# A change to a kernel

A Trainium2 kernel in raw Bass. Each change is traced through the code before it is run; then its result is given, and at the end why.

## The inputs

From the reference program:

~~~python
kernel_name = 'mk_adaln_d2_jaxref_r8_20d611'
~~~

The reference program's inputs, by name, type and shape:

~~~text
L0_attn_x: float32 [8, 256, 256]
L0_attn_Wq: float32 [256, 256]
L0_attn_Wk: float32 [256, 64]
L0_attn_Wv: float32 [256, 64]
L0_attn_Wo: float32 [256, 256]
L0_ffn_W1: float32 [1024, 256]
L0_ffn_W2: float32 [256, 1024]
L0_ffn_W3: float32 [1024, 256]
L0_c: float32 [8, 256]
L0_wmod: float32 [256, 1536]
L1_attn_Wq: float32 [256, 2048]
L1_attn_bq: float32 [2048]
L1_attn_Wk: float32 [256, 128]
L1_attn_bk: float32 [128]
L1_attn_Wv: float32 [256, 128]
L1_attn_bv: float32 [128]
L1_attn_Wo: float32 [2048, 256]
L1_attn_bo: float32 [256]
L1_ffn_gate_w: float32 [16, 256]
L1_ffn_w13: float32 [16, 352, 256]
L1_ffn_w2: float32 [16, 256, 176]
L1_ffn_sw13: float32 [704, 256]
L1_ffn_sw2: float32 [256, 352]
L1_c: float32 [8, 256]
L1_wmod: float32 [256, 1536]
~~~

## The kernel

This version passes the check below. Parts that the changes do not touch are left out, as marked.

~~~python
from contextlib import ExitStack
import concourse.bass as bass
from concourse import mybir
import numpy as np
F32 = mybir.dt.float32
F32R = mybir.dt.float32r
BF16 = mybir.dt.bfloat16
ALU = mybir.AluOpType
ACT = mybir.ActivationFunctionType
AX = mybir.AxisListType
P = 128
NB = 8
T = 256
D = 256
KC = D // P
TT = T // P
KV = 8
REP = 4
DH = 8
HID = 1024
HT = HID // P
EXP = 16
# ... lines 23 to 26 left out
MT = (MOE + P - 1) // P
HEADS1 = 16
# ... lines 29 to 32 left out
EARLY = 8
BF16_ONE = 0x3f80
NC = EXP + 1
C_ID, C_HAD, C_MASK, C_COS, C_SIN = 0, P, 2 * P, 3 * P, 3 * P + T
C_ONES = C_SIN + T
C_ALL = C_ONES + 1
S_Q = C_ALL
S_K = S_Q + REP * 2 * P
S_ALL = S_K + 2 * 2 * P
# ... lines 42 to 76 left out
def spread(ap, axis, n):
    shape = list(ap.shape)
    shape[axis] = n
    return ap.to_broadcast(shape)
def wait(eng, sem, b, per, n):
    v = b * per + n
    if isinstance(v, int) and v <= 0:
        return
    eng.wait_ge(sem, v)
# ... lines 86 to 93 stand in the diff
    def __call__(self, eng, ins, hold=True):
# ... lines 95 to 101 stand in the diff
    with ctx:
        def sb(name, shape, dt=F32):
            return ctx.enter_context(nc.sbuf_tensor(name, shape, dt))
        def sem(name):
            return ctx.enter_context(nc.semaphore(name))
        XA = sb("residual", [P, NB * TT, D])
        IDT = sb("ident", [P, P])
        ident = IDT[:, :]
        WK1 = sb("wk1", [P, KC, P])
        WV1 = sb("wv1", [P, KC, P])
        BC1 = sb("bias_kv1", [P, 2])
        WO1 = sb("wo1_summed", [P, D])
        BO1 = sb("bo1", [P, D])
        GW = sb("gate_w", [P, KC, EXP])
        CT = sb("cond_T", [P, 2, KC, NB])
        CS = sb("cond_silu", [P, 2, KC, NB])
        MODC = sb("mod_cols", [P, 2, NB, 8])
        MB_ = [sb("mod_b_attn", [P, 4]), sb("mod_b_ffn", [P, 4])]
        GB_ = [sb("gate_b_attn", [P, D]), sb("gate_b_ffn", [P, D])]
        IDB = sb("ident_bf16", [P, P], BF16)
# ... lines 122 to 143 left out
        TW = 4 * P + D
        SETUP = aliased("setup_area", [P, EARLY * 2 * TW])
        WHI_A = sb("moe_high_a", [P, EARLY, TW], F32R)
        RAW_A = aliased("moe_raw_a", [P, EARLY, TW])
        WLO_A = sb("moe_low_a", [P, EARLY, TW], F32R)
        WMOD = SETUP[:, 0:6144].rearrange("p (l k n) -> p l k n", l=2, k=KC)
        WO1RAW = SETUP[:, 0:4096].rearrange("p (h d) -> p h d", h=HEADS1)
        W2RAW = SETUP[:, 6144:8192].rearrange("p (a d) -> p a d", a=HT)
        W2PING = SETUP[:, 8192:10240].rearrange("p (a d) -> p a d", a=HT)
        SELQK = SETUP[:, 10240:10240 + S_ALL - S_Q]
# ... lines 154 to 156 left out
        CON = s0("constants", [P, C_ALL])
# ... lines 158 to 160 left out
        mask_b = s0("mask_bf16", [P, P], BF16)
        SELQ = s0("sel_q", [P, REP, 2, P], F32R)
        SELK = s0("sel_k", [P, 2, 2, P], F32R)
        WQ = s0("wq", [P, KC, 2, D])
        WK = s0("wk", [P, KC, 2, 64])
        WV = s0("wv", [P, KC, 64])
        WO = s0("wo", [P, KC, D])
        W13H = s0("w13_high", [P, KC, 2, HID], F32R)
        W13RAW = aliased("w13_raw", [P, KC, 2, HID])
        W13L = s0("w13_low", [P, KC, 2, HID], F32R)
        W2HI = s0("w2_hadamard_high", [P, HT, D], F32R)
# ... lines 172 to 178 left out
        VA = s0("v_aug", [P, TT, KV, 32])
# ... lines 180 to 182 left out
        PR = [s0("probs0", [P, 6 * T]), s0("probs1", [P, 6 * T])]
        MODR = PR[0][0:NB, :]
        GR = PR[1][0:NB, 0:2 * D].rearrange("b (s d) -> b s d", s=2)
        GT = PR[1][0:NB, 2 * D:4 * D].rearrange("b (s d) -> b s d", s=2)
        OS = s0("ctx_raw", [P, KV, T])
        W2F = OS
# ... lines 189 to 192 left out
        LATE = MT - EARLY
        LOTS = [0, 1, 3, 6, 10, 14, LATE]
# ... lines 195 to 197 left out
        SELC = sb("sel_expert", [3 * NC, MT * P], BF16)
# ... lines 199 to 217 left out
        def moe_tile(j, k, h, rows):
            hi, lo, n = (WHI_A, WLO_A, j) if j < EARLY else (WHI_B, WLO_B, j - EARLY)
            at = (2 * h + k) * P
# ... lines 221 to 224 left out
        PS = ctx.enter_context(nc.psum_tensor("psum", [P, 8, 512], F32))
        SPA = PS[:, 0:2, :].rearrange("p b n -> p (b n)")
        SPB = PS[:, 2, :]
        ring = [PS[:, i, :] for i in range(4)]
        OP = PS[:, 4, :]
# ... lines 230 to 235 stand in the diff
        B_NMT = ring[3]
        B_OT = (ring[1], ring[2], ring[3], OP)
        B_XNT, B_CTXT, B_WO = ring[0], ring[1], ring[2]
        CB = OP
        GUP1 = [PS[:, 5, :], PS[:, 6, :], PS[:, 3, :]]
        def bank1(j):
            last = MT - 1
# ... lines 243 to 258 stand in the diff
                "gate_in", "mv", "rstd", "xn", "xnT", "hT", "hT_split", "x_done")}
        L = [dict(attn=names(0, "a"), ffn=names(0, "f")), dict(attn=names(1, "a"), ffn=names(1, "f"))]
        s = {n: sem(n) for n in (
# ... lines 262 to 266 left out
            "gu1_ps", "cb_ps", "tanh1", "act1", "gated1", "hid1", "high1", "low1", "down1_used", "ffn1_read",
# ... lines 268 to 275 stand in the diff
        def xtile(b, tt):
            if isinstance(b, int):
                return XA[:, b * TT + tt, :]
# ... lines 279 to 307 left out
        def late_at(ia, jf, j):
# ... lines 309 to 311 left out
            if isinstance(jf, int) and jf == 0:
                n = 8 + j
            return n if n is not None and n < LATE else None
# ... lines 315 to 348 stand in the diff
                src = gate_rows[layer, b:b + 1, side, :] if isinstance(b, int) else \
                    gate_rows[layer, bass.ds(b, 1), side, :]
                sp.dma_start(GB_[side][:, :], spread(src, 0, P)).then_inc(n["gate_in"], 16)
            def turn0(ia, jf, nxt):
                if jf is not None:
# ... lines 354 to 359 stand in the diff
                            row = 3 * DH + hl
# ... lines 361 to 366 stand in the diff
                if prev is not None:
# ... lines 368 to 370 left out
            def store(b):
                wait(sp, L[1]["ffn"]["x_done"], b, 1, 1)
# ... lines 373 to 375 left out
            sp.wait_ge(L[0]["attn"]["x_done"], NB)
            sp.wait_ge(L[0]["ffn"]["x_done"], NB)
            for n, lot in enumerate(ld_late):
# ... lines 379 to 385 stand in the diff
        @block.gpsimd
        def _(po):
            n_ = [0]
            def step(ins):
                n_[0] += 1
# ... lines 391 to 397 stand in the diff
                st = norm_steps[layer, which]
                st.start(b)
                wait(po, m["mv"], b, 1, 1)
                wait(po, m["xn"], b, 1, 0)
                stand(po, turns["pool"])
                st(po, po.tensor_scalar(VE[side][:, :], MV[side][:, :, 1], EPS, None, ALU.add))
                po.tensor_tensor(RS[side][:, :], VE[side][:, :], HALF[:, :], ALU.pow).then_inc(m["rstd"], 1)
            def low_tile(j, b, per, high, low):
                i, _ = slot(j, per)
                wait(po, s[high], b, per, j + 1)
# ... lines 408 to 425 stand in the diff
                hi, raw, lo = (w[:, b, :] if isinstance(b, int) else
                               w[:, bass.ds(b, 1), :].rearrange("p a n -> p (a n)") for w in (WHI_A, RAW_A, WLO_A))
                if isinstance(b, int) and b == 0:
                    po.wait_ge(ld_early, 16)
                po.tensor_copy(hi, raw).then_inc(early_done, 1)
                wait(po, early_done, b, 2, 1)
                stand(po, turns["pool"])
                po.tensor_tensor(lo, raw, hi.bitcast(F32), ALU.subtract).then_inc(early_done, 1)
            def turn0(ia, jf, nxt):
# ... lines 435 to 437 left out
                if jf is not None:
                    norm(0, "ffn", jf)
                if ia is not None:
                    if isinstance(ia, int) and ia == 0:
# ... lines 442 to 448 stand in the diff
                        pb = PR[g % 2][:, 4 * T:6 * T].rearrange("p (r t) -> p r t", r=REP)
                        for n, pr in enumerate((pa, pb)):
                            wait(po, s["exp_done"], ia, 2 * KV, 2 * g + n + 1)
                            stand(po, turns["pool"])
                            po.affine_select(out=pr, in_=pr, compare_op=ALU.is_ge, fill=0.0, base=0,
                                             pattern=[[0, REP], [1, P]], channel_multiplier=-1).then_inc(s["masked"], 1)
                        if g in POOL0_CTX:
                            tile(POOL0_CTX[g])
                        if g == 4 and nxt is not None:
                            norm(0, "attn", nxt)
                    tile(7)
# ... lines 460 to 465 stand in the diff
                for j in range(MT - 1):
# ... lines 467 to 473 left out
                    if n is not None:
                        po.wait_ge(late_high, n + 1)
                        po.tensor_tensor(WLO_B[:, n, :], RAW_B[:, n, :], WHI_B[:, n, :].bitcast(F32), ALU.subtract)\
                            .then_inc(late_done, 1)
                if jf is not None:
                    low_tile(MT - 1, jf, MT, "high1", "low1")
# ... lines 480 to 490 stand in the diff
                nc.scalar.activation(HFH[:, :, :], HTT[1][:, :, :], ACT.Copy).then_inc(m["hT_split"], 1)
            def tanh0(b, j):
                wait(act, s["gu0_ps"], b, HT, j + 1)
                i, before = slot(j, HT)
                wait(act, s["low0"], b, HT, before + 1)
                nc.scalar.activation(HB[i][:, :], GUP[j % 2][:, 0:T], ACT.Tanh, scale=0.5).then_inc(s["tanh0"], 1)
            def high_tile(j, b, per, hid, used, high):
                wait(act, s[hid], b, per, j + 1)
                i, before = slot(j, per)
                wait(act, s[used], b, per, before + 1)
                nc.scalar.activation(HH[i][:, :], HB[i][:, :], ACT.Copy).then_inc(s[high], 1)
            def modulate(layer, which, b, bank):
                side = 0 if which == "attn" else 1
                m = L[layer][which]
                wait(act, mod_cols_in[layer][side], b, 1, 1)
                wait(act, m["xnT"], b, 1, 1)
                if which == "ffn":
                    wait(act, m["hT_split"], b, 2, 0)
                for k in range(KC):
                    ins = nc.scalar.activation(HTT[side][:, k, :], bank[:, k * T:(k + 1) * T], ACT.Identity,
                                               scale=MB_[side][:, 2 + k:3 + k], bias=MB_[side][:, k:k + 1])
                ins.then_inc(m["hT"], 1)
# ... lines 513 to 521 left out
            def turn0(ia, jf, nxt):
# ... lines 523 to 529 left out
                def evac_qst(m):
                    wait(act, s["qst_ps"], b, 4, m + 1)
                    half = slice(0, 2) if m % 2 == 0 else slice(2, 4)
                    nc.scalar.activation(QST[:, m // 2, half, :].rearrange("p r t -> p (r t)"), B_QST[m],
                                         ACT.Copy).then_inc(s["qst_act"], 1)
                def evac_nmT(c):
                    wait(act, s["nmT_ps"], b, 2, c + 1)
                    wait(act, rows_in[c], b, 32, 0)
                    nc.scalar.activation(NMT[:, c, :], B_NMT[0:32, 0:T], ACT.Copy).then_inc(s["nmT_done"], 1)
# ... lines 539 to 548 left out
                    split_hT(0, jf)
# ... lines 550 to 555 stand in the diff
                    high(0)
# ... lines 557 to 565 left out
                    if isinstance(b, int) and b == 0:
                        act.wait_ge(gates_stored, 32)
                        act.wait_ge(consts_ready, 1)
# ... lines 569 to 577 left out
                    if nxt is not None:
                        modulate(0, "attn", nxt, B_XNT)
                    tanh(7)
# ... lines 581 to 586 stand in the diff
                else:
                    tanh(0)
                    for j in range(1, HT):
# ... lines 590 to 596 stand in the diff
            def tanh1(b, j):
# ... lines 598 to 602 left out
            def chain(what, b):
# ... lines 604 to 607 left out
                if what == "kv":
                    wait(act, s["kv1_ps"], b, 1, 1)
                    nc.scalar.activation(KT1, ring[1][:, 0:T], ACT.Identity, bias=BC1[:, 0:1]).then_inc(s["kv1_done"], 1)
                    nc.scalar.activation(VT1, ring[1][:, T:2 * T], ACT.Identity, bias=BC1[:, 1:2]).then_inc(s["kv1_done"], 1)
                if what == "v":
                    wait(act, s["v1T_ps"], b, 1, 1)
                    nc.scalar.activation(V1.rearrange("p i d -> p (i d)"), ring[2][:, 0:T], ACT.Copy).then_inc(s["v1_done"], 1)
# ... lines 615 to 619 left out
                if what == "probsT":
                    wait(act, s["pT1_ps"], b, 1, 1)
                    nc.scalar.activation(PT1[:, :, :].rearrange("p i t -> p (i t)"), ring[2], ACT.Copy).then_inc(s["pT1_done"], 1)
                if what == "ctx":
                    wait(act, s["o1_ps"], b, 1, 1)
                    nc.scalar.activation(OT1, ring[1][:, 0:T], ACT.Copy).then_inc(s["o1_done"], 1)
# ... lines 626 to 630 left out
            def turn1(ia, jf, prev):
                if jf is not None:
# ... lines 633 to 635 left out
                    nc.scalar.activation(CTT[:, :], ring[0].bitcast(BF16)[0:3 * NC, 0:T], ACT.Copy).then_inc(s["cT_done"], 1)
                    tanh1(jf, 0)
                for j in range(MT - 1):
# ... lines 639 to 641 left out
                    if ia is not None:
# ... lines 643 to 649 stand in the diff
                        wait(act, s["gu1_ps"], jf, MT, MT)
# ... lines 651 to 655 left out
        def _(dve):
            n_ = [0]
            def step(ins):
# ... lines 659 to 677 stand in the diff
                st = norm_steps[layer, which]
                st.start(b)
                if not (layer == 0 and which == "attn" and isinstance(b, int) and b == 0):
                    shifts(layer, which, b)
                if which == "ffn":
                    wait(dve, L[layer]["attn"]["x_done"], b, 1, 1)
                elif layer == 1:
                    wait(dve, L[0]["ffn"]["x_done"], b, 1, 1)
                stand(dve, turns["dve"])
                for tt in range(TT):
                    ins = dve.bn_stats(ST[side][:, tt, :], xtile(b, tt))
                st(dve, ins)
                stand(dve, turns["dve"])
                dve.bn_aggr(MV[side][:, 0, :], ST[side][:, 0, :])
                dve.bn_aggr(MV[side][:, 1, :], ST[side][:, 1, :]).then_inc(m["mv"], 1)
            def norm(layer, which, b):
                side = 0 if which == "attn" else 1
                m = L[layer][which]
                wait(dve, m["mv"], b, 1, 1)
                wait(dve, m["rstd"], b, 1, 1)
                wait(dve, m["xnT"], b, 1, 0)
                for tt in range(TT):
                    ins = dve.tensor_scalar(XN[side][:, tt, :], xtile(b, tt), MV[side][:, tt, 0:1],
                                            RS[side][:, tt:tt + 1], ALU.subtract, ALU.mult)
                ins.then_inc(m["xn"], 1)
# ... lines 703 to 713 left out
            def residual(layer, which, b, ps, Y, st, filled, per, read, bias=None):
                m = L[layer][which]
                g = spread(GB_[0 if which == "attn" else 1][:, :].rearrange("p (a d) -> p a d", a=1), 1, TT)
                wait(dve, s[filled], b, per, per)
                wait(dve, m["gate_in"], b, 16, 16)
                src = ps.rearrange("p (t d) -> p t d", t=TT)
                if bias is not None:
                    dve.tensor_tensor(Y, src, spread(bias[:, :].rearrange("p (a d) -> p a d", a=1), 1, TT),
                                      ALU.add).then_inc(s[read], 1)
                    wait(dve, s[read], b, 1, 1)
                    st(dve, dve.tensor_tensor(Y, Y, g, ALU.mult))
                else:
# ... lines 726 to 743 stand in the diff
                    ins = dve.tensor_scalar(mc[:, a, 1, :, :], mt[:, a, 1, :, :], 1.0, None, ALU.add)
                ins.then_inc(modc_ready, 1)
# ... lines 746 to 751 stand in the diff
                if l == 1:
                    dve.wait_ge(gates_stored, 16)
# ... lines 754 to 759 stand in the diff
                o = dst.rearrange("p (n s h) d -> p n s (h d)", s=2, h=h)
                dve.tensor_tensor(o[:, :, 0, :], v[:, :, 0, :], v[:, :, 1, :], ALU.add)
                ins = dve.tensor_tensor(o[:, :, 1, :], v[:, :, 0, :], v[:, :, 1, :], ALU.subtract)
                if h < 4:
# ... lines 764 to 769 stand in the diff
                rows, n = (P if c < 2 else 64), {2: 1, 0: 2, 1: 3}[c]
# ... lines 771 to 779 left out
                dve.tensor_tensor(QR[0:rows, c, :], RT[0:rows, 0, :], RT[0:rows, 1, :], ALU.add).then_inc(s["qk_rot"], 1)
# ... lines 781 to 795 left out
            def turn0(ia, jf, nxt):
# ... lines 797 to 818 left out
                if ia is not None:
# ... lines 820 to 826 left out
                        low_hT(0, jf)
# ... lines 828 to 833 stand in the diff
                                residual0(prev)
                        if g == KV - 1:
                            split_maxima(1)
# ... lines 837 to 843 stand in the diff
                        wait(dve, s["oT_ps"], b, 4, n + 1)
                        v = B_OT[n].rearrange("p (g r e) -> p g r e", g=4, r=REP)
# ... lines 846 to 853 left out
                    for g in range(KV):
# ... lines 855 to 859 left out
                        if g in DVE0_CTX:
# ... lines 861 to 867 stand in the diff
                    contexts(2)
                    contexts(3)
                    tile(7)
                    if nxt is not None:
                        if prev is not None:
                            wait(dve, L[0]["ffn"]["x_done"], prev, 1, 1)
# ... lines 874 to 884 left out
            a1 = Steps(ch["dve_a1"], 3)
            r1 = Steps(ch["dve_r1"], 14)
# ... lines 887 to 980 left out
        def _(pe):
            mm = nc.tensor.matmul
            def xnT(layer, which, b, bank):
                side = 0 if which == "attn" else 1
                m = L[layer][which]
                wait(pe, m["xn"], b, 1, 1)
                for k in range(KC):
                    for tt in range(TT):
                        ins = nc.tensor.transpose(bank[:, k * T + tt * P:k * T + (tt + 1) * P],
                                                  XN[side][:, tt, k * P:(k + 1) * P], ident)
                ins.then_inc(m["xnT"], 1)
            def product3(out, terms, low_ready=None):
                first = True
                for mi, wi in ((0, 0), (0, 1), (1, 0)):
                    if mi == 1 and low_ready is not None:
                        low_ready()
                    for n, (w, m) in enumerate(terms):
                        last = mi == 1 and n == len(terms) - 1
# ... lines 999 to 1034 stand in the diff
                    wait(pe, L[0]["ffn"]["hT_split"], b, 2, 1)
                    low = lambda: wait(pe, L[0]["ffn"]["hT_split"], b, 2, 2)
                else:
                    low = None
                wait(pe, s["hid0"], b, HT, j - 1)
# ... lines 1040 to 1043 left out
                ins.then_inc(s["gu0_ps"], 1)
            def down(b, j, low, used, read, per, W):
# ... lines 1046 to 1051 stand in the diff
                                 start=(j == 0 and tt == 0 and n == 0), stop=(j == per - 1 and n == 2),
                                 skip_group_check=True)
# ... lines 1054 to 1060 left out
            def proj_k(b):
                wait(pe, L[0]["attn"]["hT"], b, 1, 1)
                for h in range(2):
                    for k in range(KC):
                        ins = mm(B_K[0:64, h * T:(h + 1) * T], WK[:, k, h, :], HTT[0][:, k, :],
# ... lines 1066 to 1071 stand in the diff
                                 start=(k == 0), stop=(k == KC - 1))
                ins.then_inc(s["v_ps"], 1)
            def turn0(ia, jf, nxt):
# ... lines 1075 to 1077 left out
                def parts(n):
                    if jf is not None:
# ... lines 1080 to 1091 stand in the diff
                                     start=(hl == 0), stop=(hl == 1))
# ... lines 1093 to 1106 left out
                    if jf is not None:
                        wait(pe, s["hid0"], jf, HT, 0)
# ... lines 1109 to 1144 left out
                    def maxT(c):
# ... lines 1146 to 1151 left out
                        for tt in range(TT):
                            ins = nc.tensor.transpose(B_NMT[0:32, tt * P:(tt + 1) * P],
                                                      NMS[:, tt, c, :, :, :].rearrange("p h g r -> p (h g r)").bitcast(F32), ident)
                        ins.then_inc(s["nmT_ps"], 1)
# ... lines 1156 to 1161 stand in the diff
                            q_stack(3)
# ... lines 1163 to 1212 left out
                    if nxt is not None:
                        if jf is not None:
                            wait(pe, s["hid0"], jf, HT, HT - 1)
                        proj_k(nxt)
                    wait(pe, s["ctx_done"], b, 4, 4)
                    for k in range(KC):
                        for tt in range(TT):
                            ins = nc.tensor.transpose(B_CTXT[:, k * T + tt * P:k * T + (tt + 1) * P],
                                                      CX[:, tt, k * P:(k + 1) * P], ident)
# ... lines 1222 to 1227 stand in the diff
                            ins = mm(B_WO[:, tt * D:(tt + 1) * D], CXT[:, k, tt * P:(tt + 1) * P], WO[:, k, :],
                                     start=(k == 0), stop=(k == KC - 1))
                    ins.then_inc(s["wo_ps"], 1)
                else:
                    down0(prev, HT - 2)
                    down0(prev, HT - 1)
                    wait(pe, s["hid0"], jf, HT, 0)
# ... lines 1235 to 1314 left out
            def turn1(ia, jf, prev):
# ... lines 1316 to 1331 left out
                for j in range(MT - 1):
                    if jf is not None:
# ... lines 1334 to 1336 left out
                            down1(jf, j - 1)
# ... lines 1338 to 1346 stand in the diff
def kernel(**inputs):
# ... lines 1348 to 1395 left out
~~~

## The check

Each version is built for the chip and then run in the instruction-level simulator with its race detector on. The run must end, and the outputs must be finite and agree with the reference within bounds. A version can fail by a data race, a semaphore race, a deadlock, NaN or inf, wrong values, a read of memory that it has not written, or a refusal by the build. The simulator fills memory that was never written with NaN and refuses most reads of bytes that still belong to an earlier tile.

## Change 1, to the kernel above

~~~diff
--- before.py
+++ after.py
@@ -86,8 +86,8 @@
 def stand(eng, turns):
     eng.sem_inc(turns, 1)
 class Steps:
-    def __init__(self, sem, per):
-        self.sem, self.per, self.b, self.n = sem, per, 0, 0
+    def __init__(self, sem, per, base=0):
+        self.sem, self.per, self.base, self.b, self.n = sem, per, base, 0, 0
     def start(self, b):
         assert self.n in (0, self.per), (self.sem.name if hasattr(self.sem, "name") else "", self.n, self.per)
         self.b, self.n = b, 0
@@ -95,7 +95,7 @@
         ins.then_inc(self.sem, 1)
         self.n += 1
         if hold:
-            eng.wait_ge(self.sem, self.b * self.per + self.n)
+            eng.wait_ge(self.sem, self.base + self.b * self.per + self.n)
 def adaln_two_layers(nc, x, consts, selrows, cT, wmod, wq, wk, wv, wo, w13, w2, wk1, wv1, bcol1, wo1, bo1,
                      gate, moe, gate_rows, out):
     ctx = ExitStack()
@@ -230,6 +230,8 @@
         GUP = [PS[:, 5, :], PS[:, 6, :]]
         FO = PS[:, 7, :]
         CTX = [OP, ring[3]]
+        B_MOD = [(ring[0], ring[1], ring[2]), (GUP[0], GUP[1], FO)]
+        B_MODT = [ring[3], GUP[0]]
         B_Q, B_K, B_V = (ring[0], OP), GUP[0], ring[3]
         B_KST, B_QST = ring[1], (ring[3], ring[0], ring[3], ring[3])
         B_MAX = (ring[1], ring[0], ring[2], OP)
@@ -243,16 +245,17 @@
             if j == last:
                 return GUP1[1], j - 2
             return GUP1[j % 3], (j - 3 if j >= 3 else {0: last - 3, 1: last, 2: last - 1}[j] - MT)
-        (ld_x, ld_consts, ld_w0, ld_w13, ld_w2, ld_mod, ld_wo1, ld_l1, ld_early, ld_sel) = (
+        ld_mod1, ld_selqk = sem("ld_mod1"), sem("ld_sel_qk")
+        (ld_x, ld_consts, ld_w0, ld_w13, ld_w2, ld_mod, ld_wo1, ld_l1, ld_early) = (
             sem(n) for n in ("ld_x", "ld_constants", "ld_attn0", "ld_w13", "ld_w2raw", "ld_mod", "ld_wo1raw",
-                             "ld_attn1", "ld_moe_early", "ld_sel"))
+                             "ld_attn1", "ld_moe_early"))
         ld_late = [sem(f"ld_moe_late{i}") for i in range(len(LOTS) - 1)]
         gates_stored, out_stored = sem("gates_stored"), sem("out_stored")
         dve_setup, pool_setup, act_setup = sem("dve_setup"), sem("pool_setup"), sem("act_setup")
         (cs_ready, mod_ps, mod_sb, modT_ps, modc_ready, gr_ready, w2_ps, w2_ping, w2_done, w2_split, w13_split,
-         wo1_done, consts_ready, late_high, late_done, early_done) = (sem(n) for n in (
+         wo1_done, wo1_ps, consts_ready, late_high, late_done, early_done) = (sem(n) for n in (
             "cond_ready", "mod_in_psum", "mod_in_sbuf", "modT_in_psum", "mod_cols_ready", "gate_rows_ready",
-            "w2_in_psum", "w2_evacuated", "w2_ready", "w2_split", "w13_split", "wo1_ready", "consts_ready",
+            "w2_in_psum", "w2_evacuated", "w2_ready", "w2_split", "w13_split", "wo1_ready", "wo1_in_psum", "consts_ready",
             "late_high", "late_done", "early_done"))
         def names(layer, which):
             return {n: sem(f"{n}_{layer}{which}") for n in (
@@ -268,8 +271,7 @@
             "kv1_ps", "kv1_done", "v1T_ps", "v1_done", "s1_ps", "nmb1", "exp1", "p1_norm", "pT1_ps", "pT1_done",
             "o1_ps", "o1_done", "wo1_ps", "wo1_read",
             "lg_ps", "lmax", "lexp", "csplit", "cT_ps", "cT_done")}
-        ch = {k: sem("steps_" + k) for k in ("dve_a0", "dve_f0", "dve_a1", "dve_r1", "dve_n0a", "dve_n0f",
-                                             "dve_n1a", "dve_n1f", "pool_0a", "pool_0f", "pool_1a", "pool_1f")}
+        ch = {k: sem("steps_" + k) for k in ("dve_a0", "dve_f0", "dve_a1", "dve_r1", "dve_na", "dve_nf", "pool_a", "pool_f")}
         rows_in = [sem(f"rows_in{c}") for c in range(2)]
         mod_cols_in = [[sem(f"mod_cols_in_{l}{w}") for w in "af"] for l in range(2)]
         turns = {e: sem("turns_" + e) for e in ("dve", "pe", "pool")}
@@ -315,34 +317,30 @@
         block = ctx.enter_context(nc.Block())
         @block.sync
         def _(sp):
-            sp.dma_start(CT[:, :, :, :], cT).then_inc(ld_mod, 16)
+            sp.dma_start(CT[:, :, :, :], cT).then_inc(ld_x, 16)
+            sp.dma_start(XA[:, 0:TT, :], x[0:T, :].rearrange("(n p) d -> p n d", p=P)).then_inc(ld_x, 16)
+            sp.dma_start(WMOD[:, 0, :, :], wmod[:, 0, :, :]).then_inc(ld_mod, 16)
             sp.dma_start(CON[:, :], consts[:, 0:C_ALL]).then_inc(ld_consts, 16)
             sp.dma_start(IDT[:, :], consts[:, C_ID:C_ID + P]).then_inc(ld_consts, 16)
-            sp.dma_start(SELQK, consts[:, S_Q:S_ALL]).then_inc(ld_consts, 16)
-            sp.dma_start(XA[:, 0:TT, :], x[0:T, :].rearrange("(n p) d -> p n d", p=P)).then_inc(ld_x, 16)
-            sp.dma_start(WMOD, wmod).then_inc(ld_mod, 16)
-            sp.dma_start(WQ[:, :, :, :], wq).then_inc(ld_w0, 16)
+            sp.dma_start(W2RAW, w2).then_inc(ld_w2, 16)
             sp.dma_start(WK[:, :, :, :], wk).then_inc(ld_w0, 16)
             sp.dma_start(WV[:, :, :], wv).then_inc(ld_w0, 16)
-            sp.dma_start(W2RAW, w2).then_inc(ld_w2, 16)
-            sp.dma_start(WO[:, :, :], wo).then_inc(ld_w0, 16)
+            sp.dma_start(WQ[:, :, :, :], wq).then_inc(ld_w0, 16)
+            sp.dma_start(SELQK, consts[:, S_Q:S_ALL]).then_inc(ld_selqk, 16)
+            sp.dma_start(WMOD[:, 1, :, :], wmod[:, 1, :, :]).then_inc(ld_mod1, 16)
             sp.dma_start(W13RAW[:, :, :, :], w13).then_inc(ld_w13, 16)
+            sp.dma_start(WO[:, :, :], wo).then_inc(ld_l1, 16)
             sp.dma_start(XA[:, TT:NB * TT, :], x[T:NB * T, :].rearrange("(n p) d -> p n d", p=P)).then_inc(ld_x, 16)
             sp.dma_start(WK1[:, :, :], wk1).then_inc(ld_l1, 16)
             sp.dma_start(WV1[:, :, :], wv1).then_inc(ld_l1, 16)
             sp.dma_start(BC1[:, :], bcol1).then_inc(ld_l1, 16)
             sp.dma_start(BO1[:, :], spread(bo1.rearrange("(a d) -> a d", a=1), 0, P)).then_inc(ld_l1, 16)
             sp.dma_start(GW[:, :, :], gate).then_inc(ld_l1, 16)
-            for l in range(2):
+            def store_gates(l):
                 sp.wait_ge(gr_ready, l + 1)
                 sp.dma_start(gate_rows[l], GR[:, :, :]).then_inc(gates_stored, 16)
                 sp.wait_ge(gates_stored, 16 * (l + 1))
-            sp.wait_ge(mod_ps, 6)
-            sp.dma_start(WO1RAW, wo1).then_inc(ld_wo1, 16)
-            sp.wait_ge(wo1_done, 1)
-            sp.wait_ge(w2_done, 1)
-            sp.wait_ge(consts_ready, 1)
-            sp.dma_start(RAW_A[:, :, :], moe[:, 0:EARLY, :]).then_inc(ld_early, 16)
+            store_gates(0)
             def gate_row(layer, side, b):
                 n = L[layer]["attn" if side == 0 else "ffn"]
                 wait(sp, n["x_done"], b, 1, 0)
@@ -354,6 +352,13 @@
                     gate_row(0, 1, jf)
                 if ia is not None:
                     gate_row(0, 0, ia)
+                    if isinstance(ia, int) and ia == 0:
+                        store_gates(1)
+                    if isinstance(ia, int) and ia == 1:
+                        sp.wait_ge(wo1_done, 1)
+                        sp.wait_ge(w2_done, 1)
+                        sp.wait_ge(act_setup, 2)
+                        sp.dma_start(RAW_A[:, :, :], moe[:, 0:EARLY, :]).then_inc(ld_early, 16)
                     for c in range(2):
                         wait(sp, s["nmT_done"], ia, 2, c + 1)
                         for hl in range(2):
@@ -361,6 +366,9 @@
                             sp.dma_start(
                                 QST[row:P:32, c, :, :].rearrange("g r t -> g (r t)").bitcast(F32),
                                 NMT[16 * hl:16 * hl + 16, c, :]).then_inc(rows_in[c], 16)
+                    if isinstance(ia, int) and ia == 0:
+                        sp.wait_ge(mod_ps, 6)
+                        sp.dma_start(WO1RAW, wo1).then_inc(ld_wo1, 16)
             def turn1(ia, jf, prev):
                 if ia is not None:
                     gate_row(1, 0, ia)
@@ -379,7 +387,7 @@
                 lo, hi = LOTS[n], LOTS[n + 1]
                 sp.dma_start(RAW_B[:, lo:hi, :], moe[:, EARLY + lo:EARLY + hi, :]).then_inc(lot, 16)
                 if n == 1:
-                    sp.dma_start(SELC[:, :], selrows.bitcast(BF16)).then_inc(ld_sel, 16)
+                    sp.dma_start(SELC[:, :], selrows.bitcast(BF16)).then_inc(lot, 16)
             layer1_turns(sp, turn1)
             store(NB - 1)
             sp.wait_ge(out_stored, 16 * NB)
@@ -391,7 +399,7 @@
                 ins.then_inc(pool_setup, 1)
                 po.wait_ge(pool_setup, n_[0])
             step(po.memset(HALF[:, :], -0.5))
-            norm_steps = {(l, w): Steps(ch[f"pool_{l}{w[0]}"], 1) for l in (0, 1) for w in ("attn", "ffn")}
+            norm_steps = {(l, w): Steps(ch[f"pool_{w[0]}"], 1, l * NB) for l in (0, 1) for w in ("attn", "ffn")}
             def norm(layer, which, b):
                 side = 0 if which == "attn" else 1
                 m = L[layer][which]
@@ -408,18 +416,10 @@
                 po.tensor_tensor(HL[i][:, :], HB[i][:, :], HH[i][:, :].bitcast(F32), ALU.subtract)\
                     .then_inc(s[low], 1)
             def setup_splits():
-                po.wait_ge(ld_wo1, 16)
-                h = HEADS1 // 2
-                while h > 1:
-                    step(po.tensor_tensor(WO1RAW[:, 0:h, :], WO1RAW[:, 0:h, :], WO1RAW[:, h:2 * h, :], ALU.add))
-                    h //= 2
-                po.tensor_tensor(WO1[:, :], WO1RAW[:, 0, :], WO1RAW[:, 1, :], ALU.add).then_inc(wo1_done, 1)
-                po.wait_ge(w2_done, 1)
-                step(po.tensor_copy(W2HI[:, :, :], W2F[:, :, :]))
+                po.wait_ge(w2_split, 1)
                 po.tensor_tensor(W2LO[:, :, :], W2F[:, :, :], W2HI[:, :, :].bitcast(F32), ALU.subtract)\
                     .then_inc(w2_split, 1)
-                po.wait_ge(ld_w13, 16)
-                step(po.tensor_copy(W13H[:, :, :, :], W13RAW[:, :, :, :]))
+                po.wait_ge(w13_split, 1)
                 po.tensor_tensor(W13L[:, :, :, :], W13RAW[:, :, :, :], W13H[:, :, :, :].bitcast(F32), ALU.subtract)\
                     .then_inc(w13_split, 1)
             def early(b):
@@ -442,7 +442,8 @@
                         setup_splits()
                     for j in range(3):
                         tile(j)
-                    early(ia)
+                    if not (isinstance(ia, int) and ia == 0):
+                        early(ia - 1)
                     tile(3)
                     for g in range(KV):
                         pa = PR[g % 2][:, 0:4 * T].rearrange("p (r t) -> p r t", r=REP)[:, :, 0:P]
@@ -460,6 +461,7 @@
                 else:
                     for j in range(HT):
                         tile(j)
+                    early(jf)
             norm(0, "attn", 0)
             layer0_turns(po, turn0)
             def turn1(ia, jf, prev):
@@ -480,11 +482,19 @@
             layer1_turns(po, turn1)
         @block.scalar
         def _(act):
-            act.wait_ge(ld_mod, 32)
+            act.wait_ge(ld_x, 32)
             nc.scalar.activation(CS[:, :, :, :], CT[:, :, :, :], ACT.Tanh, scale=0.5).then_inc(act_setup, 1)
             act.wait_ge(w2_ps, 1)
             nc.scalar.activation(W2PING.rearrange("p a d -> p (a d)"), PS[:, 4:8, :].rearrange("p b n -> p (b n)"),
                                  ACT.Copy, scale=1.0 / 64).then_inc(w2_ping, 1)
+            def high_weights():
+                act.wait_ge(ld_selqk, 16)
+                nc.scalar.activation(SELQ[:, :, :, :], SELQK[:, 0:S_K - S_Q].rearrange("p (r h n) -> p r h n", r=REP, h=2),
+                                     ACT.Copy)
+                nc.scalar.activation(SELK[:, :, :, :], SELQK[:, S_K - S_Q:S_ALL - S_Q].rearrange("p (c h n) -> p c h n", c=2, h=2),
+                                     ACT.Copy).then_inc(act_setup, 1)
+                act.wait_ge(w2_done, 1)
+                nc.scalar.activation(W2HI[:, :, :], W2F[:, :, :], ACT.Copy).then_inc(w2_split, 1)
             def split_hT(layer, b):
                 m = L[layer]["ffn"]
                 wait(act, m["hT"], b, 1, 1)
@@ -550,6 +560,9 @@
                 if ia is not None:
                     evac_qst(0)
                     evac_qst(1)
+                    if isinstance(b, int) and b == 0:
+                        act.wait_ge(ld_w13, 16)
+                        nc.scalar.activation(W13H[:, :, :, :], W13RAW[:, :, :, :], ACT.Copy).then_inc(w13_split, 1)
                     tanh(0)
                     evac_qst(2)
                     tanh(1)
@@ -581,6 +594,9 @@
                     wait(act, s["ctxT_ps"], b, 1, 1)
                     nc.scalar.activation(CXT.rearrange("p k t -> p (k t)"), B_CTXT, ACT.Copy)\
                         .then_inc(s["ctxT_done"], 1)
+                    if isinstance(b, int) and b == 0:
+                        act.wait_ge(wo1_ps, 1)
+                        nc.scalar.activation(WO1[:, :], FO[:, 0:D], ACT.Copy).then_inc(wo1_done, 1)
                     high(7)
                     if nxt is not None:
                         start0(nxt)
@@ -590,7 +606,8 @@
                         tanh(j)
                         high(j - 1)
                     high(HT - 1)
-            modulate(0, "attn", 0, ring[3])
+            modulate(0, "attn", 0, B_XNT)
+            high_weights()
             act.wait_ge(consts_ready, 1)
             start0(0)
             layer0_turns(act, turn0)
@@ -643,7 +660,8 @@
                         chain(STEPS_ACT.get(j), ia)
                     n = late_at(ia, jf, j)
                     if n is not None:
-                        act.wait_ge(ld_late[max(i for i in range(len(ld_late)) if LOTS[i] <= n)], 16)
+                        lot = max(i for i in range(len(ld_late)) if LOTS[i] <= n)
+                        act.wait_ge(ld_late[lot], 32 if lot == 1 else 16)
                         nc.scalar.activation(WHI_B[:, n, :], RAW_B[:, n, :], ACT.Copy).then_inc(late_high, 1)
                 if ia is not None:
                     if jf is not None:
@@ -659,19 +677,12 @@
                 n_[0] += 1
                 ins.then_inc(dve_setup, 1)
                 dve.wait_ge(dve_setup, n_[0])
-            dve.wait_ge(ld_consts, 48)
-            dve.tensor_copy(SELQ[:, :, :, :], SELQK[:, 0:S_K - S_Q].rearrange("p (r h n) -> p r h n", r=REP, h=2))
-            dve.tensor_copy(SELK[:, :, :, :], SELQK[:, S_K - S_Q:S_ALL - S_Q].rearrange("p (c h n) -> p c h n", c=2, h=2))
-            dve.tensor_copy(mask_b[:, :], CON[:, C_MASK:C_MASK + P])
-            dve.tensor_copy(IDB[:, :], ident)
-            step(dve.memset(VA[:, :, :, :], 0.0))
-            dve.memset(VA[:, :, :, DH:DH + 1], 1.0).then_inc(consts_ready, 1)
             dve.wait_ge(act_setup, 1)
             step(dve.scalar_tensor_tensor(CS[:, :, :, :].rearrange("p l k b -> p (l k b)"),
                                           CS[:, :, :, :].rearrange("p l k b -> p (l k b)"), 1.0,
                                           CT[:, :, :, :].rearrange("p l k b -> p (l k b)"), ALU.add, ALU.mult))
             dve.tensor_scalar(CS[:, :, :, :], CS[:, :, :, :], 0.5, None, ALU.mult).then_inc(cs_ready, 1)
-            norm_steps = {(l, w): Steps(ch[f"dve_n{l}{w[0]}"], 1) for l in (0, 1) for w in ("attn", "ffn")}
+            norm_steps = {(l, w): Steps(ch[f"dve_n{w[0]}"], 1, l * NB) for l in (0, 1) for w in ("attn", "ffn")}
             def mean(layer, which, b):
                 side = 0 if which == "attn" else 1
                 m = L[layer][which]
@@ -726,18 +737,15 @@
                     dve.tensor_tensor(Y, src, g, ALU.mult).then_inc(s[read], 1)
                     wait(dve, s[read], b, 1, 1)
                 dve.tensor_tensor(xboth(b), xboth(b), Y, ALU.add).then_inc(m["x_done"], 1)
-            dve.wait_ge(ld_x, 16)
-            mean(0, "attn", 0)
-            norm(0, "attn", 0)
-            for l in range(2):
-                for c in range(3):
-                    dve.wait_ge(mod_ps, 3 * l + c + 1)
-                    if l == 1 and c == 0:
-                        dve.wait_ge(modT_ps, 1)
-                    dve.tensor_copy(MODR[:, c * 512:(c + 1) * 512], ring[c][0:NB, :]).then_inc(mod_sb, 1)
+            def mod_rows(l, c):
+                dve.wait_ge(mod_ps, 3 * l + c + 1)
+                if l == 1 and c == 0:
+                    dve.wait_ge(modT_ps, 1)
+                dve.tensor_copy(MODR[:, c * 512:(c + 1) * 512], B_MOD[l][c][0:NB, :]).then_inc(mod_sb, 1)
+            def mod_cols(l):
                 dve.wait_ge(mod_sb, 3 * l + 3)
                 dve.wait_ge(modT_ps, l + 1)
-                mt = ring[3][:, 0:64].rearrange("p (a s k b) -> p a s k b", a=2, s=2, k=KC)
+                mt = B_MODT[l][:, 0:64].rearrange("p (a s k b) -> p a s k b", a=2, s=2, k=KC)
                 mc = MODC[:, l, :, :].rearrange("p b (a s k) -> p a s k b", a=2, s=2)
                 for a in range(2):
                     dve.tensor_copy(mc[:, a, 0, :, :], mt[:, a, 0, :, :])
@@ -746,6 +754,7 @@
                 if l == 0:
                     dve.wait_ge(modc_ready, 1)
                     shifts(0, "attn", 0)
+            def gates(l):
                 g = MODR[:, :].rearrange("p (a c d) -> p a c d", a=2, c=3)[:, :, 2, :]
                 step(dve.scalar_tensor_tensor(GT[:, :, :], g, -1.0, g, ALU.mult, ALU.max))
                 step(dve.tensor_scalar(GT[:, :, :], GT[:, :, :], 0.25, None, ALU.max))
@@ -754,6 +763,17 @@
                 step(dve.tensor_scalar(GR[:, :, :], g, 0.0, 2.0, ALU.is_ge, ALU.mult))
                 step(dve.tensor_scalar(GR[:, :, :], GR[:, :, :], -1.0, None, ALU.add))
                 dve.tensor_tensor(GR[:, :, :], GR[:, :, :], GT[:, :, :], ALU.mult).then_inc(gr_ready, 1)
+            dve.wait_ge(ld_x, 32)
+            mean(0, "attn", 0)
+            norm(0, "attn", 0)
+            for c in range(3):
+                mod_rows(0, c)
+            mod_cols(0)
+            dve.wait_ge(ld_consts, 32)
+            dve.tensor_copy(mask_b[:, :], CON[:, C_MASK:C_MASK + P])
+            dve.tensor_copy(IDB[:, :], ident)
+            step(dve.memset(VA[:, :, :, :], 0.0))
+            dve.memset(VA[:, :, :, DH:DH + 1], 1.0).then_inc(consts_ready, 1)
             dve.wait_ge(w2_ping, 1)
             for h, src, dst in ((1, W2PING, W2RAW), (2, W2RAW, W2PING), (4, W2PING, W2F[:, :, :])):
                 v = src.rearrange("p (n s h) d -> p n s (h d)", s=2, h=h)
@@ -764,6 +784,7 @@
                     step(ins)
                 else:
                     ins.then_inc(w2_done, 1)
+            gates(0)
             a0 = Steps(ch["dve_a0"], 2 + 4)
             f0 = Steps(ch["dve_f0"], HT)
             def rotate(b, c):
@@ -828,6 +849,12 @@
                     low_qk(b, 1)
                     for g in range(KV):
                         maxima(g)
+                        if isinstance(b, int) and b == 0:
+                            if g < 3:
+                                mod_rows(1, g)
+                            if g == 3:
+                                mod_cols(1)
+                                gates(1)
                         if g == 3:
                             split_maxima(0)
                             if prev is not None:
@@ -837,7 +864,7 @@
                         if g in DVE0:
                             tile(DVE0[g])
                     if isinstance(b, int) and b == 0:
-                        dve.wait_ge(w2_split, 1)
+                        dve.wait_ge(w2_split, 2)
                     tile(4)
                     def contexts(n):
                         tt, q = n % 2, n // 2
@@ -861,7 +888,7 @@
                             tile(DVE0_CTX[g])
                         if g == 2 and nxt is not None:
                             if isinstance(nxt, int) and nxt == 1:
-                                dve.wait_ge(ld_x, 32)
+                                dve.wait_ge(ld_x, 48)
                             mean(0, "attn", nxt)
                         if g == 5 and nxt is not None:
                             norm(0, "attn", nxt)
@@ -999,36 +1026,32 @@
                         ins = mm(out, w[wi], m[mi], start=first, stop=last)
                         first = False
                 return ins
-            pe.wait_ge(ld_consts, 48)
-            pe.wait_ge(cs_ready, 1)
-            pe.wait_ge(ld_mod, 32)
-            for l in range(2):
-                if l == 1:
-                    pe.wait_ge(mod_sb, 3)
-                for c in range(3):
-                    for k in range(KC):
-                        ins = mm(ring[c][0:NB, :], CS[:, l, k, :], WMOD[:, l, k, c * 512:(c + 1) * 512],
-                                 start=(k == 0), stop=(k == KC - 1))
-                    ins.then_inc(mod_ps, 1)
-                if l == 1:
-                    pe.wait_ge(modc_ready, 1)
+            def mod_rows(l, c):
+                for k in range(KC):
+                    ins = mm(B_MOD[l][c][0:NB, :], CS[:, l, k, :], WMOD[:, l, k, c * 512:(c + 1) * 512],
+                             start=(k == 0), stop=(k == KC - 1))
+                ins.then_inc(mod_ps, 1)
+            def mod_cols(l):
                 pe.wait_ge(mod_sb, 3 * l + 3)
                 for a in range(2):
                     for sc in range(2):
                         for k in range(KC):
                             col = (3 * a + sc) * D + k * P
                             at = ((a * 2 + sc) * KC + k) * NB
-                            ins = nc.tensor.transpose(ring[3][:, at:at + NB], MODR[:, col:col + P], ident[0:NB, 0:NB])
+                            ins = nc.tensor.transpose(B_MODT[l][:, at:at + NB], MODR[:, col:col + P], ident[0:NB, 0:NB])
                 ins.then_inc(modT_ps, 1)
+            pe.wait_ge(cs_ready, 1)
+            pe.wait_ge(ld_mod, 16)
+            for c in range(3):
+                mod_rows(0, c)
+            pe.wait_ge(ld_consts, 32)
+            mod_cols(0)
+            xnT(0, "attn", 0, B_XNT)
             pe.wait_ge(ld_w2, 16)
             for a in range(HT):
                 ins = mm(PS[:, 4 + a // 2, (a % 2) * D:(a % 2 + 1) * D], had, W2RAW[:, a, :], start=True, stop=True)
             ins.then_inc(w2_ps, 1)
-            pe.wait_ge(modc_ready, 2)
-            xnT(0, "attn", 0, ring[3])
-            pe.wait_ge(w2_ping, 1)
-            pe.wait_ge(consts_ready, 1)
-            pe.wait_ge(ld_w0, 64)
+            pe.wait_ge(ld_w0, 48)
             pe.wait_ge(w2_ping, 1)
             def gu0(b, j):
                 if j == 0:
@@ -1046,6 +1069,8 @@
                 wait(pe, s[low], b, per, j + 1)
                 if j == 0:
                     wait(pe, s[read], b, 1, 0)
+                    if per == HT and isinstance(b, int) and b == 0:
+                        pe.wait_ge(wo1_done, 1)
                 for tt in range(TT):
                     for n, (hid, w) in enumerate(((HH, W[0]), (HH, W[1]), (HL, W[0]))):
                         ins = mm(FO[:, tt * D:(tt + 1) * D], hid[slot(j, per)[0]][:, tt * P:(tt + 1) * P], w,
@@ -1066,6 +1091,8 @@
                                  start=(k == 0), stop=(k == KC - 1))
                 ins.then_inc(s["k_ps"], 1)
             def proj_v(b):
+                if isinstance(b, int) and b == 0:
+                    pe.wait_ge(modc_ready, 1)
                 for tt in range(TT):
                     for k in range(KC):
                         ins = mm(B_V[:, tt * 64:(tt + 1) * 64], HTT[0][:, k, tt * P:(tt + 1) * P], WV[:, k, :],
@@ -1080,12 +1107,15 @@
                         for what, j in PE0.get(n, ()):
                             (gu0 if what == "gu" else down0)(jf, j)
                 if isinstance(jf, int) and jf == 0:
-                    pe.wait_ge(w13_split, 1)
-                    pe.wait_ge(w2_split, 1)
+                    pe.wait_ge(w13_split, 2)
+                    pe.wait_ge(w2_split, 2)
                 if ia is not None:
                     proj_q(b, 0)
                     proj_q(b, 1)
                     wait(pe, s["qk_split"], b, 3, 1)
+                    if isinstance(b, int) and b == 0:
+                        pe.wait_ge(act_setup, 2)
+                        pe.wait_ge(consts_ready, 1)
                     for c in range(2):
                         for hl, src in enumerate((QH, QL)):
                             ins = mm(B_KST[:, c * T:(c + 1) * T], SELK[0:64, c, hl, :], src[0:64, 2, :],
@@ -1156,6 +1186,13 @@
                     for g in range(KV):
                         scores(g)
                         parts(g)
+                        if isinstance(b, int) and b == 0:
+                            if g == 0:
+                                pe.wait_ge(ld_mod1, 16)
+                            if g < 3:
+                                mod_rows(1, g)
+                            if g == 3:
+                                mod_cols(1)
                         if g == 1:
                             q_stack(2)
                         if g == 2:
@@ -1222,6 +1259,12 @@
                     ins.then_inc(s["ctxT_ps"], 1)
                     if nxt is not None:
                         proj_v(nxt)
+                    if isinstance(b, int) and b == 0:
+                        pe.wait_ge(ld_wo1, 16)
+                        for h in range(HEADS1):
+                            ins = mm(FO[:, 0:D], ident, WO1RAW[:, h, :], start=(h == 0), stop=(h == HEADS1 - 1))
+                        ins.then_inc(wo1_ps, 1)
+                        pe.wait_ge(ld_l1, 96)
                     wait(pe, s["ctxT_done"], b, 1, 1)
                     for tt in range(TT):
                         for k in range(KC):
@@ -1338,9 +1381,9 @@
                         cb(jf, j + 1)
                     if ia is not None:
                         chain(STEPS_PE.get(j), ia)
-            pe.wait_ge(ld_l1, 80)
+            pe.wait_ge(ld_l1, 96)
             pe.wait_ge(wo1_done, 1)
-            pe.wait_ge(ld_sel, 16)
+            pe.wait_ge(ld_late[1], 32)
             layer1_turns(pe, turn1)
             down1(NB - 1, MT - 2)
             down1(NB - 1, MT - 1)
~~~

### Trace

1. Hunks in order.
 - `Steps` gains `base`, added to its wait value.
 - `B_MOD` and `B_MODT` name banks 0,1,2 / 5,6,7 and banks 3 / 5.
 - Semaphores `ld_mod1`, `ld_sel_qk`, `wo1_in_psum` are added. `ld_sel` and four step semaphores go.
 - SP: loads are reordered, `CT` counts on `ld_x`, `WO` on `ld_l1`, and WMOD is halved. `store_gates(1)`, the WO1RAW load and the RAW_A load move into turns 0 and 1. SELC counts on `ld_late[1]`.
 - Pool: loses the WO1 tree and the high copies, and `early` runs one turn later.
 - ACT: takes SELQ, SELK, W2HI, W13H and WO1.
 - DVE: layer-1 `mod_rows`, `mod_cols` and `gates` move into turn 0, g 0 to 3.
 - PE: the same move, plus 16 identity matmuls into FO, with new waits.

2. Load counts.
 - `ld_x`: CT 16, first XA 32, rest of XA 48. ACT and DVE wait for 32, and DVE waits for 48 before `mean(0, "attn", 1)`. The Trainium skill warns that a shared semaphore can be filled early by a later DMA, and the rest of XA is in flight at the wait for 32. Could that be reported? The checked version waits `ld_x` at 16 with that same later XA load in flight on the same SP queue. The form is thus one this check accepted, though chip order is not promised by it.
 - `ld_w0`: WK, WV, WQ = 48, matched by PE.
 - `ld_l1`: WO, WK1, WV1, BC1, BO1, GW = 96, matched. WO is read after `pe.wait_ge(ld_l1, 96)`.
 - `ld_consts`: CON and IDT = 32.
 - `ld_late[1]`: lot 1 (n = 1, 2) plus SELC = 32. ACT uses 32 if `lot == 1`, and PE uses 32.

3. `Steps` base. Layer 0 ends `dve_na` at 8. Layer 1, b = 0, waits 8 + 0 + 1 = 9, and b = 7 waits 16. Separate objects keep the assertion on n valid. On DVE and on Pool every layer-0 attn norm precedes the layer-1 ones, so one engine drives each counter in order. This closes.

4. Setup on PE. Matmuls write banks 0,1,2 after `cs_ready` and `ld_mod` 16. `ident` is first read after `ld_consts` 32. `mod_cols(0)` waits `mod_sb` 3, so banks 0 to 2 have been read before `xnT(0, "attn", 0, B_XNT)` rewrites bank 0. Bank 3 is read by DVE until `modc_ready` 1, and `proj_v(0)` waits for it before writing B_V, which is bank 3. `proj_q(0)` rewrites bank 0 only after ACT's modulate has read it. The W2 product uses banks 4 to 7, and `w2_ping` is waited before projections.

5. Cycle in setup? DVE norm gives `xn`, PE gives `xnT` and then `w2_ps`. ACT writes W2PING, modulates, and waits `w2_done`. DVE's W2 chain needs only `w2_ping`, which ACT issued earlier. `consts_ready` is raised before that chain. `mod_cols(0)` feeds ACT through `shifts(0, "attn", 0)`. There is no loop.

6. High copies. SELQ and SELK are written by ACT after `ld_selqk`, with the count on the second copy making `act_setup` 2. PE waits 2 before its first SELK matmul. `w2_split` takes 1 from ACT and then Pool, which waits for 1, makes it 2. `w13_split` has the same chain, so Pool's W13L write cannot pass ACT's read of W13RAW. PE waits 2 on both before jf = 0, and DVE waits `w2_split` 2 where it waited 1. No wait can be met by the wrong engine's increment.

7. Setup area in floats.
 - WMOD is 0 to 6143, WO1RAW 0 to 4095, W2RAW 6144 to 8191, W2PING 8192 to 10239, SELQK 10240 to 11775.
 - WHI_A holds 8 × 768 = 6144, and RAW_A follows it if `aliased` overlays the next tensor, which its name and the old ordering suggest (the helper is left out).
 - The WO1RAW load waits `mod_ps` 6, so both WMOD halves have been read.
 - The RAW_A load waits `w2_done`, `act_setup` 2 and `wo1_done`, which cover W2PING, SELQK and WO1RAW in turn.
 - Pool's `early(0)` writes WHI_A only after `ld_early`.

8. Layer-1 modulation inside turn 0.
 - Bank 5 held B_K. PE waited `qk_split` 1 after DVE's rotation had read it. Banks 6 and 7 have been free since `w2_ping`.
 - g = 0: PE waits `ld_mod1`, writes bank 5, and `mod_ps` becomes 4. DVE copies it to MODR after `modT_ps` 1.
 - g = 2: bank 7, `mod_ps` 6, `mod_sb` 6.
 - g = 3: PE waits `mod_sb` 6 and transposes into bank 5. DVE waits `modT_ps` 2, copies, then `gates(1)`.
 - The next write of bank 5 is `proj_k(1)`, which waits the hT built from DVE's norm in the context loop, after `mod_cols(1)` on DVE. This closes.

9. MODR, GT and GR lie in PR[0] and PR[1]. Does exp overwrite them? ACT waits `gates_stored` 32. That count follows `gates(1)`, which follows `modT_ps` 2. `gates(1)` rewrites GR after `gates_stored` 16. The old MODR reads in `gates(0)` are under `step` waits. Whether another tensor aliases PR is left out; the printed guard sits at exp only.

10. Deadlock around `store_gates(1)`. SP stops in turn 0 before the row DMAs. DVE reaches `gates(1)` at g = 3, before `split_maxima(0)`, so it does not need the rows. PE's q_stack at g = 1, 2 needs ACT's evac_qst; ACT stops between them only for `ld_w13`, an unconditional load. The exact place of ACT's `gates_stored` wait among left-out lines follows `high(0)`, after `evac_qst(2)`. No cycle is visible.

11. WO1. After its rows SP loads WO1RAW. PE runs 16 matmuls `ident` times a head, start at h = 0, stop at h = 15, into FO[:, 0:256], within one bank. `mod_sb` 6 covers the earlier DVE read of FO. ACT copies after `wo1_ps`, and `wo1_done` gates `down` for b = 0, j = 0. ACT raises `ctxT_done` before waiting on `wo1_ps`, and PE needs `ctxT_done` only after `wo1_ps`. Operands are fp32 SBUF and PSUM output, legal for PE. The sum is the same sixteen heads.

12. `early` shift. Turn 0 skips, turn 1 runs `early(0)`, turn 7 runs `early(6)`, and the last turn (ia None, jf 7) runs `early(7)`: eight calls, 16 counts. Is turn 1 peeled with an int? The kept test `isinstance(jf, int) and jf == 0` needs jf = 0 as an int, which goes with ia = 1. SP issues RAW_A after the gate row needing attention x_done 1, from the end of turn 0. Layer-1 readers come after Pool's layer-1 rstd, itself behind `early(7)`; the skill says Pool instructions are no barrier between cores, but that Pool norm stands on waits, and PE's own `early_done` wait is in left-out lines.

13. Weighing. Every moved read has a producer wait, and the totals 32, 48, 96 and 32 agree. The riskiest new access is DVE and PE using bank 5 and MODR inside turn 0, closed by `mod_sb` 6, `modT_ps` 2 and ACT's `gates_stored` 32. What remains is left-out aliasing and turn order. The forecast is that the version passes.

Verdict before the run: it passes the check (chance of passing: 80 in 100).

### Result

The version failed with a semaphore race.

~~~text
SemaphoreRace: SP (I-65) increments semaphore 102:ld_x from 32 to 48 and is not ordered after Activation (I-899)'s wait for it >= 32, which can be met by SP (I-52) (incremented it to 16), SP (I-53) (incremented it to 32) and also by SP (I-53) (incremented it to 32) and this update: on hardware the wait may pass after either.
~~~

## Trying a fix

Step 2 raised this hazard and then dismissed it. Counting SP's loads, I-52 is `CT`, I-53 the first XA slice and I-65 the rest of XA, all on `ld_x`. The activation engine's wait for 32 is meant to count I-52 and I-53, but the message shows that I-53 and I-65 can also reach 32, with `CT` not counted. I-65 is ordered neither after that wait nor after both counted increments. The accepted wait for 16 proves nothing for this wait for 32. Moving `CT` onto `ld_x` set this off. DVE's wait for 32 has the same slip. The late load needs a semaphore of its own, waited before `mean(0, "attn", nxt)`; that mends both waits and keeps the load order. The other load totals of step 2, 32, 48, 96 and 32, count every load on their semaphores.

~~~diff
--- before.py
+++ after.py
@@ -246,5 +246,5 @@
                 return GUP1[1], j - 2
             return GUP1[j % 3], (j - 3 if j >= 3 else {0: last - 3, 1: last, 2: last - 1}[j] - MT)
-        ld_mod1, ld_selqk = sem("ld_mod1"), sem("ld_sel_qk")
+        ld_mod1, ld_selqk, ld_xrest = sem("ld_mod1"), sem("ld_sel_qk"), sem("ld_x_rest")
         (ld_x, ld_consts, ld_w0, ld_w13, ld_w2, ld_mod, ld_wo1, ld_l1, ld_early) = (
             sem(n) for n in ("ld_x", "ld_constants", "ld_attn0", "ld_w13", "ld_w2raw", "ld_mod", "ld_wo1raw",
@@ -331,5 +331,5 @@
             sp.dma_start(W13RAW[:, :, :, :], w13).then_inc(ld_w13, 16)
             sp.dma_start(WO[:, :, :], wo).then_inc(ld_l1, 16)
-            sp.dma_start(XA[:, TT:NB * TT, :], x[T:NB * T, :].rearrange("(n p) d -> p n d", p=P)).then_inc(ld_x, 16)
+            sp.dma_start(XA[:, TT:NB * TT, :], x[T:NB * T, :].rearrange("(n p) d -> p n d", p=P)).then_inc(ld_xrest, 16)
             sp.dma_start(WK1[:, :, :], wk1).then_inc(ld_l1, 16)
             sp.dma_start(WV1[:, :, :], wv1).then_inc(ld_l1, 16)
@@ -889,5 +889,5 @@
                         if g == 2 and nxt is not None:
                             if isinstance(nxt, int) and nxt == 1:
-                                dve.wait_ge(ld_x, 48)
+                                dve.wait_ge(ld_xrest, 16)
                             mean(0, "attn", nxt)
                         if g == 5 and nxt is not None:
~~~

`ld_x` now ends at 32, so both waits for 32 need `CT` and the first XA slice, and no other increment remains. `ld_xrest` has one load and one printed wait, both 16. Change 1 removed five semaphores and added three, so one more stays below the accepted version's number. A left-out wait on `ld_x` at 48 would hang, which is unlikely. The larger risk is a second fault in the moved setup work that this race hid. A pass is more likely than not. Chance of passing: 74 in 100.

The patched version passed the check.

The pass confirms that ending `ld_x` at 32 removes the race, and that the two 16s on `ld_xrest` agree. It does not test the mended DVE wait apart from ACT's, and the patched version was not run on a chip. The patch cures the fault by giving the late load its own count. It adds no wait and costs only one semaphore; the load order and the rest of change 1 stay.

## Why change 1 failed

The deciding rule is that an increment which a wait did not count is safe when it is ordered after the wait, or after the increments that the wait counted. Here neither holds. Sharing one queue does not supply that order: the Trainium skill's DMA page says that a DMA's sixteen increments come from engines that finish independently, and that completion is not first in, first out per issuing engine.

Before the change `CT` shared `ld_mod` only with the `WMOD` load. ACT waited for 32, the full total of the two, so no third load could stand in for `CT`.

A chip could be harmed too: the same page reports stale partitions from in-flight DMAs that share a semaphore.

The trace in hindsight. Step 2 went wrong. It met the hazard, restated the skill's warning, then closed it with "The form is thus one this check accepted". That compares unlike cases. The earlier kernel's `dve.wait_ge(ld_x, 16)` stood behind `act_setup`, and so behind ACT's wait for `ld_mod` 32, which counted `WMOD`, a load issued after the first XA slice on the same queue, while in the change ACT waits for 32 on `ld_x` with no wait before it. Its passing proved nothing about the waits for 32.

Listing the three `.then_inc(ld_x, 16)` lines beside the waits for 32, with no SP wait between the loads, would have shown the alternative sum 16 + 16 before the run.

The totals that step 13 lists do agree, but for `ld_x` the total was 48, and only DVE's later wait asked for it. Step 13's claim that every moved read has a producer wait fails for ACT's read of `CT`, and it placed the greatest risk on bank 5 and MODR. The totals in step 2 for `ld_w0`, `ld_l1`, `ld_consts` and `ld_late[1]` do hold, and the patched version keeps them.

To carry over. When a change regroups DMA loads onto shared semaphores, list every increment of each one. It is enough that each increment which a wait does not count be ordered after that wait, or after the increments that it counts. Where neither can be shown, give the late load its own semaphore. An earlier version's passing with a partial threshold is no evidence for a new one.
